# Masked graph attention, multi-head attention and a SiLU feed-forward layer

A Trainium2 kernel in raw Bass, and a series of changes to it. Each change is traced through the code, then its result is given.

Two attention passes and a feed-forward pass follow one another, each over 16 tiles of four 128-row blocks. SP issues the loads and stores, PE multiplies and transposes, ACT takes exponentials and copies PSUM out, DVE adds, reduces and evacuates, and Pool finishes the normalised rows. Most matrix operands are split into a `HIGH` and a `LOW` part, and products are summed over the three pairs in `PARTS`. In attention, scores go through `s_bank`, turned probabilities through `t_bank`, the next tile's projections through `j_bank` and the output through `o_bank`, while step n already scores block n + 1. Counting semaphores with values computed from the tile and block number order the engines.

## The inputs

The reference program's inputs, by name, type and shape:

~~~text
x: float32 [64, 128, 384]
adj: float32 [64, 128, 128]
L0_gnn_Wq: float32 [384, 384]
L0_gnn_Wk: float32 [384, 384]
L0_gnn_Wv: float32 [384, 384]
L0_gnn_bv: float32 [384]
L0_gnn_Wo: float32 [384, 384]
L0_gnn_bo: float32 [384]
L1_gnn_wq: float32 [384, 384]
L1_gnn_bq: float32 [384]
L1_gnn_wk: float32 [384, 384]
L1_gnn_bk: float32 [384]
L1_gnn_wv: float32 [384, 384]
L1_gnn_bv: float32 [384]
L1_gnn_wo: float32 [384, 384]
L1_gnn_bo: float32 [384]
L1_gnn_w1: float32 [384, 1536]
L1_gnn_b1: float32 [1536]
L1_gnn_w2: float32 [1536, 384]
L1_gnn_b2: float32 [384]
L1_gnn_alpha1: float32 [384]
L1_gnn_gamma1: float32 [384]
L1_gnn_alpha2: float32 [384]
L1_gnn_gamma2: float32 [384]
~~~

## The kernel

This version passes the check below. Parts that the changes do not touch are left out, as marked.

~~~python
from contextlib import ExitStack
import concourse.bass as bass
from concourse import mybir
F32 = mybir.dt.float32
F32R = mybir.dt.float32r
ALU = mybir.AluOpType
ACT = mybir.ActivationFunctionType
AX = mybir.AxisListType
P = 128
D = 384
DC = D // P
G = 4
TOK = G * P
HIGH, LOW = 0, 1
PARTS = [(HIGH, HIGH), (HIGH, LOW), (LOW, HIGH)]
LOWEST = -3.4028234663852886e38
LN_EPS = 1e-5
RMS_EPS = 1e-6
def at_least(eng, sem, value):
    if isinstance(value, int) and value <= 0:
        return
    eng.wait_ge(sem, value)
# ... lines 23 to 28 left out
def walk_tiles(eng, tiles, body):
    for p in range(2):
        body(p, 0, p)
    with eng.Fori(1, tiles // 2 - 1) as pair:
        for p in range(2):
            body(pair * 2 + p, pair, p)
    for p in range(2):
        body(tiles - 2 + p, tiles // 2 - 1, p)
def attention_pass(nc, tag, x_in, xT_in, adj_in, wq_in, wk_in, wv_in, wo_in, bq_in, bk_in, bv_in, bo_in,
                   alpha_in, gamma_in, out, heads, masked,
                   x_nat, x_loaded, x_ahead, ahead, stored, stored_before):
    B = x_in.shape[0]
    TILES = B // G
    DH = D // heads
    SCALE = float(D if masked else DH) ** -0.5
    HB = 4
    NB = heads // HB
    DHP = 32 if DH == 32 else 64
    OC = heads * DHP // P
    HPC = P // DHP
# ... lines 49 to 54 left out
    NBLK = len(blocks)
# ... lines 56 to 64 left out
    XS = 0 if given else DC
    USE = {"X": 0, "K": XS, "Q": XS + DC, "V": XS + 2 * DC}
    USES = XS + 2 * DC + G
    HIGHS = XS + 2 * DC
    XP = 2 if given else 1
    with ExitStack() as ctx:
        def sb(name, shape, dt=F32):
            return ctx.enter_context(nc.sbuf_tensor(f"{tag}_{name}", shape, dt))
        def sem(name):
            return ctx.enter_context(nc.semaphore(f"{tag}_{name}"))
# ... lines 75 to 107 left out
        stats = sb("stats", [P, 6])
        mean_var = sb("mean_var", [P, 2, 2])
        scalars = sb("scalars", [P, 4])
        minus_half = sb("minus_half", [P, 1])
        bank = ctx.enter_context(nc.psum_tensor(f"{tag}_bank", [P, 8, 512], F32))
        s_bank = bank[:, 0:NB, :]
        t_bank = bank[:, 3:5, :]
        j_bank = bank[:, 5:7, :]
        o_bank = bank[:, 7, :]
        w_loaded = [sem(f"w_loaded{i}") for i in range(4)]
        vectors_loaded = sem("vectors_loaded")
        bias_scaled = sem("bias_scaled")
        blk_zeroed = sem("blk_zeroed")
        zeroed = sem("zeroed")
# ... lines 122 to 124 left out
        xT_staged = [sem(f"xT_staged{i}") for i in range(2)]
        xT_loaded = [sem(f"xT_loaded{i}") for i in range(2)]
        xT_high = sem("xT_high")
        xT_low = sem("xT_low")
        adj_loaded = [sem(f"adj_loaded{i}") for i in range(2)]
        k_blk_loaded = [sem(f"k_blk_loaded{i}") for i in range(2)]
        j_ready = sem("j_ready")
        s_ready = sem("s_ready")
        t_ready = sem("t_ready")
        pv_ready = sem("pv_ready")
        op_ready = sem("op_ready")
        high_done = sem("high_done")
        exp_done = sem("exp_done")
# ... lines 138 to 164 left out
        FIRST = [("X", c) for c in range(XS)] + [(k, c) for k in "KQ" for c in range(DC)] + [("V", g) for g in range(G)]
        if given:
            EARLY = [[], [], [], []]
            BEFORE = [[("K", 0)], [("K", 2)], [("Q", 1), ("Q", 2)], [("V", 1)]]
            AFTER = [[("K", 1)], [("Q", 0)], [("V", 0)], [("V", 2), ("V", 3)]]
            EXPS = [{"start": 10, "pT": 12}] * G
        else:
            EARLY = [[("X", 0), ("X", 1)], [], [], []]
            BEFORE = [[("X", 2)], [("K", 2), ("Q", 0)], [("Q", 2), ("V", 0)], [("V", 2)]]
            AFTER = [[("K", 0), ("K", 1)], [("Q", 1)], [("V", 1)], [("V", 3)]]
            EXPS = [{("X", 1): 4, "pT": 8, ("K", 0): 12}, {"start": 5, ("K", 2): 9, "pT": 12},
                    {"start": 5, ("Q", 2): 8, "pT": 12}, {"start": 4, "pT": 12}]
        is_last = lambda t: isinstance(t, int) and t == TILES - 1
        block = ctx.enter_context(nc.Block())
        weights = [(stage[0], wk_in, w_qkv[1], 1.0), (stage[1], wq_in, w_qkv[0], SCALE),
                   (stage[2], wv_in, w_qkv[2], 1.0), (stage[3], wo_in, w_o, 1.0)]
        W_READY = {"K": 1, "Q": 2, "V": 3, "O": 4}
# ... lines 182 to 186 left out
        def _(sp):
# ... lines 188 to 190 left out
            def load_x(t, p):
                sp.dma_start(x_nat[:, p, :, :], x_v[bass.ds(t, 1)].rearrange("a p g d -> p (a g) d")).then_inc(x_loaded[p], 16)
            def stage_xT(t):
                sp.dma_start(x_nat[:, t, :, :].rearrange("p g d -> p (g d)"),
                             xT_v[t]).then_inc(xT_staged[t], 16)
# ... lines 196 to 200 left out
            def load_adj(t, p):
                sp.dma_start(adj[:, p, :, :], adj_v[bass.ds(t, 1)].rearrange("a p g d -> p (a g) d")).then_inc(adj_loaded[p], 16)
# ... lines 203 to 218 left out
            def store(t, g):
                n = t * G + g
                at_least_apart(sp, fin_ready, n + 1, sp_passed)
                sp.dma_start(out_v[bass.ds(t, 1), g].rearrange("a p d -> p (a d)"), o_nat[:, g % 2, :]).then_inc(stored[g % 2], 16)
# ... lines 223 to 228 left out
            for dst, src in columns:
                with nc.allow_non_contiguous_dma(reason="bias columns, 384 elements once"):
                    sp.dma_start(dst[:, :], src.rearrange("(c p) -> p c", p=P)).then_inc(vectors_loaded, 16)
            for dst, src in vectors:
                sp.dma_start(dst[:, :], src.rearrange("(a d) -> a d", a=1).to_broadcast([P, D])).then_inc(vectors_loaded, 16)
            load_w(2)
            load_adj(0, 0)
# ... lines 236 to 248 left out
            if given:
                for i in range(2):
                    sp.wait_ge(xT_low, (i + 1) * DC)
                    load_x(i, i)
            else:
                sp.wait_ge(w_low, 2)
                for done in stored_before:
                    sp.wait_ge(done, 16 * B // 2)
                load_x(1, 1)
            load_adj(1, 1)
            def tile(t, pair, p):
                for g in range(G):
                    if not (is_last(t) and g >= 2):
                        load_k_blk(t + (g + 2) // G, (p + (g + 2) // G) % 2, (g + 2) % G)
                    if is_last(t) and g == 2:
                        sp.wait_ge(xb_ready, (TILES - 1) * G)
                        for i in range(2):
                            sp.wait_ge(stored[i], 16 * (TILES - 1) * G // 2)
                        for dst, src, loaded in ahead:
                            sp.dma_start(dst, src).then_inc(loaded, 16)
                    more = not (isinstance(t, int) and t >= TILES - 2)
                    if g < DC and more and given:
                        load_xT(t, p, g)
                    if g == 3 and more:
                        at_least_apart(sp, xb_ready, (t + 1) * G, sp_passed)
                        load_x(t + 2, p)
                    if g == 3 and more:
                        at_least_apart(sp, s_read, (t * G + G) * NB, sp_passed)
                        load_adj(t + 2, p)
                    if g >= 2:
                        store(t, g - 2)
                    elif not (isinstance(t, int) and t == 0):
                        store(t - 1, g + 2)
            walk_tiles(sp, TILES, tile)
            store(TILES - 1, 2)
            store(TILES - 1, 3)
        @block.tensor
        def _(pe):
            def free_j(u):
                at_least(pe, j_done, u - 1)
            def have_xT(t):
                if given:
                    at_least(pe, xT_low, (t + 1) * DC)
                else:
                    at_least(pe, j_done, t * USES + XS)
            def project(t, pair, p, kind, i):
                u = t * USES + USE[kind] + i
                dst = j_bank[:, (p * USES + USE[kind] + i) % 2, :]
                if kind == "X":
                    if i == 0:
                        at_least(pe, x_loaded[p], 16 * (pair + 1))
                    free_j(u)
                    for g in range(G):
                        mm = pe.transpose(dst[:, g * P:(g + 1) * P], x_nat[:, p, g, i * P:(i + 1) * P], ident[:, :])
                elif kind in "QK":
                    have_xT(t)
                    free_j(u)
                    w = w_qkv["QK".index(kind)]
                    todo = [(c, a, b) for c in range(DC) for a, b in PARTS]
                    for k, (c, a, b) in enumerate(todo):
                        mm = pe.matmul(dst, w[:, a, c, i * P:(i + 1) * P], xT[:, p % XP, b, c, :],
                                       start=k == 0, stop=k == len(todo) - 1)
                else:
                    have_xT(t)
                    free_j(u)
                    todo = [(c, a, b) for c in range(DC) for a, b in PARTS]
                    for k, (c, a, b) in enumerate(todo):
                        mm = pe.matmul(dst[:, 0:D], xT[:, p % XP, a, c, i * P:(i + 1) * P], w_qkv[2][:, b, c, :],
                                       start=k == 0, stop=k == len(todo) - 1)
                mm.then_inc(j_ready, 1)
            def score(t, p, g):
                n = t * G + g
                at_least(pe, k_blk_loaded[g % 2], 16 * (HB if DH == 32 else NBLK) * (t * 2 + g // 2 + 1))
                at_least(pe, j_done, t * USES + USE["V"])
                for b in range(NB):
                    mine = [r for r in runs if r[3] // HB == b]
                    at_least(pe, s_read, (n - 1) * NB + b + 1)
                    for k, (c, i, m, h) in enumerate(mine):
                        for a, part in enumerate(PARTS):
                            col = (h % HB) * P
                            mm = pe.matmul(s_bank[:, b, col:col + m * P], qT[:, p, part[0], c, g * P:(g + 1) * P],
                                           k_blk[:, g % 2, part[1], i:i + m, :],
                                           start=k == 0 and a == 0, stop=k == len(mine) - 1 and a == 2,
                                           skip_group_check=len(mine) > 1)
                    mm.then_inc(s_ready, 1)
            def turn(t, g, banks):
                n = t * G + g
                for q in banks:
                    at_least(pe, probs_ready, n * NB + q + 1)
                    at_least(pe, pT_ready, n * NB + q - 1)
                    for j in range(HB):
                        mm = pe.transpose(t_bank[:, (NB * g + q) % 2, j * P:(j + 1) * P],
                                          probs[:, g % 2, q * HB + j, :], ident[:, :])
                    mm.then_inc(t_ready, 1)
            def attend(t, p, g):
                n = t * G + g
                at_least(pe, j_done, t * USES + USE["V"] + g + 1)
                at_least(pe, y_ready, n)
                for h in range(heads):
                    if h % HB == 0:
                        at_least(pe, pT_ready, n * NB + h // HB + 1)
                    r = (h % HPC) * DHP
                    c = h // HPC
                    mm = pe.matmul(o_bank[r:r + DHP, c * P:(c + 1) * P], v[:, p, g, h, :], pT[:, h, :],
                                   start=True, stop=True)
                mm.then_inc(pv_ready, 1)
            def output(t, g):
                n = t * G + g
                if isinstance(t, int) and t == 0 and g == 0:
                    pe.wait_ge(w_low, W_READY["O"])
                at_least(pe, o_low_done, n + 1)
                todo = [(c, a, b) for c in range(OC) for a, b in PARTS]
                for k, (c, a, b) in enumerate(todo):
                    mm = pe.matmul(o_bank[:, 0:D], oT[:, a, c, :], w_o[:, b, c, :],
                                   start=k == 0, stop=k == len(todo) - 1)
                mm.then_inc(op_ready, 1)
            pe.wait_ge(const_made, 2)
            for kind, i in FIRST:
# ... lines 367 to 371 left out
            def tile(t, pair, p):
                for g in range(G):
                    last = is_last(t)
                    if g < G - 1:
                        score(t, p, g + 1)
                    elif not last:
                        score(t + 1, 1 - p, 0)
                    if not last:
                        for kind, i in EARLY[g]:
                            project(t + 1, pair + p, 1 - p, kind, i)
                    if g > 0:
                        output(t, g - 1)
                    elif not (isinstance(t, int) and t == 0):
                        output(t - 1, G - 1)
                    if not last:
                        for kind, i in BEFORE[g]:
                            project(t + 1, pair + p, 1 - p, kind, i)
                    turn(t, g, range(0, 2))
                    if not last:
                        for kind, i in AFTER[g]:
                            project(t + 1, pair + p, 1 - p, kind, i)
                    turn(t, g, range(2, NB))
                    attend(t, p, g)
            walk_tiles(pe, TILES, tile)
            output(TILES - 1, G - 1)
        @block.scalar
        def _(act):
            def high_w(i):
                st, _, dst, scale = weights[i]
                act.wait_ge(w_loaded[i], 16 * (n_wo if i == 3 else 1))
                act.activation(dst[:, HIGH, :, :], st, ACT.Copy, scale=scale).then_inc(w_high, 1)
            def high(t, p, kind, i):
                at_least(act, j_ready, t * USES + USE[kind] + i + 1)
                src = j_bank[:, (p * USES + USE[kind] + i) % 2, :]
                if kind == "X":
                    op = act.activation(xT[:, 0, HIGH, i, :], src, ACT.Copy)
                else:
                    dst = (qT if kind == "Q" else kT)[:, p, HIGH, i, :]
                    if biased:
                        op = act.activation(dst, src, ACT.Identity, bias=(bqs_c if kind == "Q" else bk_c)[:, i:i + 1])
# ... lines 412 to 422 left out
                if h % HB == HB - 1:
                    op.then_inc(exp_done, 1)
            def copy_pT(t, g, q):
                n = t * G + g
                at_least(act, t_ready, n * NB + q + 1)
                act.activation(pT[:, q * HB:(q + 1) * HB, :].rearrange("p h k -> p (h k)"),
                               t_bank[:, (NB * g + q) % 2, :], ACT.Copy).then_inc(pT_ready, 1)
            def high_o(t, g):
                at_least(act, pv_ready, t * G + g + 1)
                act.activation(oT[:, HIGH, :, :].rearrange("p c k -> p (c k)"), o_bank[:, 0:OC * P],
                               ACT.Copy).then_inc(o_high_done, 1)
            def high_xT(pair, p, c):
                k = p * DC + c
                at_least(act, xT_loaded[k % 2], 16 * (pair * DC + k // 2 + 1))
                act.activation(xT[:, p, HIGH, c, :], xT_raw[:, k % 2, :], ACT.Copy).then_inc(xT_high, 1)
            def high_staged(i, c):
                act.wait_ge(xT_staged[i], 16)
                act.activation(xT[:, i, HIGH, c, :], x_nat[:, i, :, :].rearrange("p g d -> p (g d)")[:, c * TOK:(c + 1) * TOK],
                               ACT.Copy).then_inc(xT_high, 1)
            if given:
                high_w(0)
# ... lines 444 to 451 left out
            if biased:
                act.wait_ge(vectors_loaded, 16 * n_vectors)
                act.activation(bqs_c[:, :], bq_c[:, :], ACT.Copy, scale=SCALE).then_inc(bias_scaled, 1)
                act.wait_ge(bias_scaled, 1)
            for kind, i in FIRST:
# ... lines 457 to 466 left out
            def tile(t, pair, p):
                for g in range(G):
                    last = is_last(t)
                    nt, ng = (t, g + 1) if g < G - 1 else (t + 1, 0)
                    done = 0
                    def exps(mark):
                        nonlocal done
                        if not (last and g == G - 1):
                            upto = heads * EXPS[g].get(mark, 0) // 12
                            for h in range(done, upto):
                                exp(nt, ng, h)
                            done = max(done, upto)
                    def highs(uses):
                        for kind, i in uses:
                            if kind != "V" and not last:
                                high(t + 1, 1 - p, kind, i)
                            exps((kind, i))
                    if given and g > 0 and not (isinstance(t, int) and t >= TILES - 2):
                        high_xT(pair, p, g - 1)
                    exps("start")
                    highs(EARLY[g] + BEFORE[g])
                    for q in range(0, 2):
                        copy_pT(t, g, q)
                    exps("pT")
                    for q in range(2, NB):
                        copy_pT(t, g, q)
                    exps("pT end")
                    highs(AFTER[g])
                    high_o(t, g)
            walk_tiles(act, TILES, tile)
        @block.vector
        def _(dve):
            dve.memset(minus_half[:, :], -0.5).then_inc(zeroed, 1)
            if DHP != DH:
                dve.memset(stage[3], 0.0).then_inc(zeroed, 1)
            def low_w(i):
                st, _, dst, scale = weights[i]
                dve.wait_ge(w_high, i + 1)
                dve.scalar_tensor_tensor(out=dst[:, LOW, :, :], in0=st, scalar=scale,
                                         in1=dst[:, HIGH, :, :].bitcast(F32), op0=ALU.mult,
                                         op1=ALU.subtract).then_inc(w_low, 1)
            def evacuate(t, p, kind, i):
                u = t * USES + USE[kind] + i
                src = j_bank[:, (p * USES + USE[kind] + i) % 2, :]
                if kind == "V":
                    at_least(dve, j_ready, u + 1)
                    op = dve.tensor_tensor(v[:, p, i, :, 0:DH], src[:, 0:D].rearrange("p (h d) -> p h d", h=heads),
                                           bv_b[:, :].rearrange("p (h d) -> p h d", h=heads), ALU.add)
                else:
                    at_least(dve, high_done, t * HIGHS + USE[kind] + i + 1)
# ... lines 517 to 524 left out
                    else:
                        op = dve.tensor_tensor(dst, src, hi.bitcast(F32), ALU.subtract)
                op.then_inc(j_done, 1)
            def add_adjacency(t, pair, p, g):
                n = t * G + g
# ... lines 530 to 547 left out
            def largest(t, g):
                dve.tensor_reduce(row_abs[:, g % 2, :], scores[:, :, :], AX.X, ALU.max,
                                  apply_absolute_value=True).then_inc(abs_done, 1)
            def weigh(t, g):
                n = t * G + g
                at_least(dve, exp_done, (n + 1) * NB)
                dst = inv_sum if masked else weight
                dve.reciprocal(dst[:, g % 2, :], row_sum[:, g % 2, :]).then_inc(inv_ready if masked else weight_ready, 1)
                if masked:
                    at_least(dve, inv_ready, n + 1)
                    at_least(dve, abs_done, n + 1)
                    dve.scalar_tensor_tensor(out=weight[:, g % 2, :], in0=row_abs[:, g % 2, :], scalar=0.0,
                                             in1=inv_sum[:, g % 2, :], op0=ALU.is_gt,
                                             op1=ALU.mult).then_inc(weight_ready, 1)
# ... lines 562 to 567 left out
            def moments(t, g):
                n = t * G + g
                at_least(dve, y_ready, n + 1)
                dve.bn_stats(stats[:, :], y[:, g % 2, :]).then_inc(stats_ready, 1)
                at_least_apart(dve, stats_ready, n + 1, dve_passed)
                dve.bn_aggr(mean_var[:, g % 2, :], stats[:, :]).then_inc(mean_var_ready, 1)
# ... lines 574 to 578 left out
            def low_staged(i, c):
                dve.wait_ge(xT_high, i * DC + c + 1)
                dve.tensor_tensor(xT[:, i, LOW, c, :], x_nat[:, i, :, :].rearrange("p g d -> p (g d)")[:, c * TOK:(c + 1) * TOK],
                                  xT[:, i, HIGH, c, :].bitcast(F32), ALU.subtract).then_inc(xT_low, 1)
# ... lines 583 to 598 left out
                        dve.memset(v[:, :, :, :, DH:DHP].rearrange("p a g h d -> p (a g h) d"), 0.0).then_inc(zeroed, 1)
                evacuate(0, 0, kind, i)
                if (kind, i) == ("V", 0):
                    add_adjacency(0, 0, 0, 0)
            if masked:
                largest(0, 0)
            weigh(0, 0)
            low_w(3)
            for c in range(DC):
                if given:
                    low_staged(1, c)
            def tile(t, pair, p):
                for g in range(G):
                    last = is_last(t)
                    final = last and g == G - 1
                    nt, npair, np_, ng = (t, pair, p, g + 1) if g < G - 1 else (t + 1, pair + p, 1 - p, 0)
                    if not final:
                        add_adjacency(nt, npair, np_, ng)
                    if not last:
                        for kind, i in EARLY[g]:
                            evacuate(t + 1, 1 - p, kind, i)
                    if g > 0:
                        residual(t, p, g - 1)
                        moments(t, g - 1)
                    elif not (isinstance(t, int) and t == 0):
                        residual(t - 1, 1 - p, G - 1)
                    if not last:
                        for kind, i in BEFORE[g]:
                            evacuate(t + 1, 1 - p, kind, i)
                    if g == 0 and not (isinstance(t, int) and t == 0):
                        moments(t - 1, G - 1)
                    if masked and not final:
                        largest(nt, ng)
                    if not final and given:
                        weigh(nt, ng)
                    if not last:
                        for kind, i in AFTER[g]:
                            evacuate(t + 1, 1 - p, kind, i)
                    if not final and not given:
                        weigh(nt, ng)
                    low_o(t, g)
# ... lines 640 to 643 left out
        def _(pool):
# ... lines 645 to 652 left out
            STEPS = 5 if rms else 3
            def add_bo(t, pair, p, g):
                n = t * G + g
                if g == 0:
                    at_least(pool, x_loaded[p], 16 * (pair + 1))
                at_least(pool, y_ready, n - 1)
                pool.tensor_tensor(xb[:, g % 2, :], x_nat[:, p, g, :], bo_b[:, :], ALU.add).then_inc(xb_ready, 1)
# ... lines 660 to 667 left out
            def finish(t, g):
                n = t * G + g
                at_least(pool, mean_var_ready, n + 1)
                at_least_apart(pool, stored[g % 2], 16 * (t * 2 + g // 2), pool_passed)
                mean, var = mean_var[:, g % 2, 0:1], mean_var[:, g % 2, 1:2]
                done = n * STEPS
                if rms:
                    pool.tensor_tensor(scalars[:, 0:1], mean, mean, ALU.mult).then_inc(pool_step, 1)
                    at_least_apart(pool, pool_step, done + 1, pool_passed)
                    pool.tensor_scalar(scalars[:, 1:2], scalars[:, 0:1], var, RMS_EPS, ALU.add, ALU.add).then_inc(pool_step, 1)
                    done = done + 1
                else:
                    pool.tensor_scalar(scalars[:, 1:2], var, LN_EPS, None, ALU.add).then_inc(pool_step, 1)
                pool.wait_ge(pool_step, done + 1)
                pool.tensor_tensor(scalars[:, 2:3], scalars[:, 1:2], minus_half[:, :], ALU.pow).then_inc(pool_step, 1)
                at_least_apart(pool, pool_step, done + 2, pool_passed)
                if rms:
                    pool.tensor_tensor(o_nat[:, g % 2, :], y[:, g % 2, :], alpha_b[:, :], ALU.mult).then_inc(pool_step, 1)
                    at_least_apart(pool, pool_step, done + 3, pool_passed)
                    pool.tensor_scalar(o_nat[:, g % 2, :], o_nat[:, g % 2, :], scalars[:, 2:3], 1.0,
                                       ALU.mult, ALU.mult).then_inc(pool_step, 1)
                    at_least_apart(pool, pool_step, done + 4, pool_passed)
                    pool.tensor_tensor(o_nat[:, g % 2, :], o_nat[:, g % 2, :], gamma_b[:, :], ALU.add).then_inc(fin_ready, 1)
                else:
                    pool.tensor_scalar(scalars[:, 3:4], mean, scalars[:, 2:3], -1.0, ALU.mult, ALU.mult).then_inc(pool_step, 1)
                    at_least_apart(pool, pool_step, done + 3, pool_passed)
                    pool.tensor_scalar(o_nat[:, g % 2, :], y[:, g % 2, :], scalars[:, 2:3], scalars[:, 3:4],
                                       ALU.mult, ALU.add).then_inc(fin_ready, 1)
            def low_xT(t, p, c):
                at_least(pool, xT_high, (t + 2) * DC + c + 1)
                pool.tensor_tensor(xT[:, p, LOW, c, :], xT_raw[:, (p * DC + c) % 2, :], xT[:, p, HIGH, c, :].bitcast(F32),
                                   ALU.subtract).then_inc(xT_low, 1)
            normalise(0, 0)
            add_bo(0, 0, 0, 0)
            def tile(t, pair, p):
                for g in range(G):
                    if g > 0:
                        finish(t, g - 1)
                    elif not (isinstance(t, int) and t == 0):
                        finish(t - 1, G - 1)
                    if g < G - 1:
                        normalise(t, g + 1)
                        add_bo(t, pair, p, g + 1)
                    elif not is_last(t):
                        normalise(t + 1, 0)
                        add_bo(t + 1, pair + p, 1 - p, 0)
                    if given and g > 0 and not (isinstance(t, int) and t >= TILES - 2):
                        low_xT(t, p, g - 1)
            walk_tiles(pool, TILES, tile)
            finish(TILES - 1, G - 1)
def feed_forward_pass(nc, x_in, h_in, w1_in, b1_in, w2_in, b2_in, alpha_in, gamma_in, out,
                      x_nat, h_nat, h_loaded, first_piece, first_loaded, stored_before):
    TILES = x_in.shape[0] // G
    FF = w1_in.shape[1]
    FC = FF // P
    LAG = 2
    TURN = 6
    RING = 3
    with ExitStack() as ctx:
        def sb(name, shape, dt=F32):
            return ctx.enter_context(nc.sbuf_tensor(f"ff_{name}", shape, dt))
        def sem(name):
            return ctx.enter_context(nc.semaphore(f"ff_{name}"))
# ... lines 731 to 749 left out
        bank = ctx.enter_context(nc.psum_tensor("ff_bank", [P, 8, 512], F32))
# ... lines 751 to 787 left out
        PC = D // P
        PIECES = 2 * FC // PC
# ... lines 790 to 804 left out
        SPLIT = [-1, -1] + [PC * (i // 2 - 1) + i % 2 for i in range(2, PIECES)]
        vectors = [(b2_b, b2_in), (gamma_b, gamma_in), (alpha_b, alpha_in)]
        @block.sync
        def _(sp):
            def load_piece(i):
                if i >= len(stages):
                    sp.wait_ge(w_low, i - len(stages) + 1)
                st, _, src = pieces[i]
                sp.dma_start(st, src).then_inc(w_loaded[i], 16)
            def load_x(t):
                sp.dma_start(x_nat[:, :, :], x_v[bass.ds(t, 1)].rearrange("a p g d -> p (a g) d")).then_inc(x_loaded, 16)
            with nc.allow_non_contiguous_dma(reason="bias column, 1536 elements once"):
                sp.dma_start(b1_c[:, :], b1_in.rearrange("(c p) -> p c", p=P)).then_inc(b1_loaded, 16)
            for i in range(1, 4):
                load_piece(i)
            for dst, src in vectors:
                sp.dma_start(dst[:, :], src.rearrange("(a d) -> a d", a=1).to_broadcast([P, D])).then_inc(vectors_loaded, 16)
            for done in stored_before:
                sp.wait_ge(done, 16 * TILES * G // 2)
            load_x(0)
            for i in range(4, PIECES):
                load_piece(i)
            def load(t):
                sp.dma_start(h_nat[:, :, :], h_v[bass.ds(t, 1)].rearrange("a p g d -> p (a g) d")).then_inc(h_loaded, 16)
                load_x(t)
            def tile(t, pair, p):
                if not is_last(t):
                    at_least_apart(sp, hT_psum, (t + 1) * DC, sp_passed)
                    at_least_apart(sp, sums_ready, 2 * (t + 1), sp_passed)
                    load(t + 1)
                if not (isinstance(t, int) and t == 0):
                    at_least_apart(sp, fin_ready, t * G, sp_passed)
                    sp.dma_start(out_v[bass.ds(t - 1, 1)].rearrange("a p g d -> p (a g) d"), o_nat[:, :, :]).then_inc(stored, 16)
            walk_tiles(sp, TILES, tile)
            sp.wait_ge(fin_ready, TILES * G)
            sp.dma_start(out_v[TILES - 1], o_nat[:, :, :]).then_inc(stored, 16)
            sp.wait_ge(stored, 16 * TILES)
        @block.tensor
        def _(pe):
            def turn(t, p, c):
                if c == 0:
                    at_least(pe, h_loaded, 16 * (t + 1))
                at_least(pe, hT_low, t * DC + c - 1)
                for g in range(G):
                    mm = pe.transpose(x_bank[:, (p + c) % 2, g * P:(g + 1) * P], h_nat[:, g, c * P:(c + 1) * P], ident[:, :])
                mm.then_inc(hT_psum, 1)
            def first(t, p, m):
                if m == 0:
# ... lines 853 to 880 left out
            def tile(t, pair, p):
                for m in range(FC):
                    first(t, p, m)
                    if m >= LAG:
                        second(t, m - LAG)
                    elif not (isinstance(t, int) and t == 0):
                        second(t - 1, FC + m - LAG)
                    if TURN <= m < TURN + DC and not is_last(t):
                        turn(t + 1, 1 - p, m - TURN)
# ... lines 890 to 893 left out
        def _(act):
            def high_pieces(step):
                for i, (st, dst, _) in enumerate(pieces):
                    if SPLIT[i] == step:
                        act.wait_ge(w_loaded[i], 16)
                        act.activation(dst[:, HIGH], st, ACT.Copy).then_inc(w_high, 1)
            def high_hT(t, p, c):
                at_least(act, hT_psum, t * DC + c + 1)
                act.activation(hT[:, p, HIGH, c, :], x_bank[:, (p + c) % 2, :], ACT.Copy).then_inc(hT_high, 1)
            for c in range(DC):
                high_hT(0, 0, c)
            high_pieces(-1)
            act.wait_ge(b1_loaded, 16)
            def tile(t, pair, p):
                for m in range(FC):
                    n = t * FC + m
                    at_least(act, f_ready, n + 1)
                    at_least(act, g_low, n - 1)
                    act.activation(act_out[:, m % 2, :], f_bank[:, m % 2, :], ACT.Silu,
                                   bias=b1_c[:, m:m + 1]).then_inc(silu_done, 1)
                    at_least(act, silu_done, n + 1)
                    act.activation(gT[:, m % RING, HIGH, :], act_out[:, m % 2, :], ACT.Copy).then_inc(g_high, 1)
                    if isinstance(t, int) and t == 0:
                        high_pieces(m)
                    if TURN <= m < TURN + DC and not is_last(t):
                        high_hT(t + 1, 1 - p, m - TURN)
            walk_tiles(act, TILES, tile)
        @block.vector
        def _(dve):
            dve.memset(minus_half[:, :], -0.5).then_inc(const_made, 1)
            def low_pieces(step):
                for i, (st, dst, _) in enumerate(pieces):
                    if SPLIT[i] == step:
                        dve.wait_ge(w_high, i + 1)
                        dve.tensor_tensor(dst[:, LOW], st, dst[:, HIGH].bitcast(F32), ALU.subtract).then_inc(w_low, 1)
            def low_hT(t, p, c):
                at_least(dve, hT_high, t * DC + c + 1)
                dve.tensor_tensor(hT[:, p, LOW, c, :], x_bank[:, (p + c) % 2, :],
                                  hT[:, p, HIGH, c, :].bitcast(F32), ALU.subtract).then_inc(hT_low, 1)
            for c in range(DC):
                low_hT(0, 0, c)
            low_pieces(-1)
            def moments(src, which, g, ready, count, stats_done, done):
                at_least(dve, ready, count)
                dve.bn_stats(stats[:, which, g, :], src[:, g, :]).then_inc(stats_done, 1)
                at_least_apart(dve, stats_done, count, dve_passed)
                dve.bn_aggr(mean_var[:, which, g, :], stats[:, which, g, :]).then_inc(done, 1)
            def add_residual(t, p, g):
                at_least(dve, y_psum, t * G + g + 1)
                at_least(dve, sums_ready, 2 * t + 1)
                dve.tensor_tensor(y[:, g, :], y_bank[:, g, 0:D], hb[:, p, g, :], ALU.add).then_inc(y_ready, 1)
            def second_sum(t, p, g):
                at_least(dve, rms_ready, t + 1)
                at_least(dve, sums_ready, 2 * t + 2)
                at_least(dve, fin_ready, t * G)
                dve.scalar_tensor_tensor(out=z[:, g, :], in0=y[:, g, :], scalar=ms[:, 2, g:g + 1], in1=alpha_b[:, :],
                                         op0=ALU.mult, op1=ALU.mult).then_inc(y_scaled, 1)
                at_least(dve, y_scaled, t * G + g + 1)
                dve.tensor_tensor(z[:, g, :], z[:, g, :], xg[:, p, g, :], ALU.add).then_inc(z_ready, 1)
            def after(t, p, step):
                if step == 1:
                    for g in range(G):
                        add_residual(t, p, g)
                elif step == 2:
                    for g in range(G):
                        moments(y, 0, g, y_ready, t * G + g + 1, y_stats, y_moments)
                elif 4 <= step < 4 + G:
                    second_sum(t, p, step - 4)
                    moments(z, 1, step - 4, z_ready, t * G + step - 4 + 1, z_stats, z_moments)
            def tile(t, pair, p):
                for m in range(FC):
                    n = t * FC + m
                    at_least(dve, g_high, n + 1)
                    dve.tensor_tensor(gT[:, m % RING, LOW, :], act_out[:, m % 2, :],
                                      gT[:, m % RING, HIGH, :].bitcast(F32), ALU.subtract).then_inc(g_low, 1)
                    if isinstance(t, int) and t == 0:
                        low_pieces(m)
                    if TURN <= m < TURN + DC and not is_last(t):
                        low_hT(t + 1, 1 - p, m - TURN)
                    if not (isinstance(t, int) and t == 0):
                        after(t - 1, 1 - p, m)
            walk_tiles(dve, TILES, tile)
            for step in range(FC):
                after(TILES - 1, 1, step)
        @block.gpsimd
        def _(pool):
# ... lines 980 to 985 left out
            STEPS = 5
# ... lines 987 to 1013 left out
            def finish(t, g):
                mean = mean_var[:, 1, g, 0:1]
                at_least_apart(pool, stored, 16 * t, pool_passed)
                pool.tensor_scalar(ms[:, 5, g:g + 1], mean, ms[:, 4, g:g + 1], -1.0, ALU.mult, ALU.mult).then_inc(shift_ready, 1)
                at_least_apart(pool, shift_ready, t * G + g + 1, pool_passed)
                pool.tensor_scalar(o_nat[:, g, :], z[:, g, :], ms[:, 4, g:g + 1], ms[:, 5, g:g + 1],
                                   ALU.mult, ALU.add).then_inc(fin_ready, 1)
            sums(0, 0)
            def tile(t, pair, p):
                if not (isinstance(t, int) and t == 0):
                    norms(t - 1)
                    for g in range(G):
                        finish(t - 1, g)
                if isinstance(t, int) and t == 0:
                    pool.wait_ge(w_low, PIECES)
                if not is_last(t):
                    sums(t + 1, 1 - p)
# ... lines 1031 to 1034 left out
def build(nc, x, xT, adj, q0, k0, v0, bv0, o0, bo0, q1, bq1, k1, bk1, v1, bv1, o1, bo1,
          w1, b1, w2, b2, alpha1, gamma1, alpha2, gamma2, out):
    x1 = nc.dram_tensor("x1", x.shape, F32, kind="Internal").ap()
    h1 = nc.dram_tensor("h1", x.shape, F32, kind="Internal").ap()
    with ExitStack() as ctx:
        def sb(name, shape):
            return ctx.enter_context(nc.sbuf_tensor(name, shape, F32))
        def sem(name):
            return ctx.enter_context(nc.semaphore(name))
        x_nat = sb("x_nat", [P, 2, G, D])
        x_loaded = [[sem(f"x_loaded{a}{i}") for i in range(2)] for a in range(2)]
        x1_stored = [sem(f"x1_stored{i}") for i in range(2)]
        h1_stored = [sem(f"h1_stored{i}") for i in range(2)]
        ahead = [(x_nat[:, 0, :, :], x1[0:G].rearrange("g p d -> p g d"), x_loaded[1][0])]
        attention_pass(nc, "a0", x, xT, adj, q0, k0, v0, o0, None, None, bv0, bo0, None, None, x1, 12, True,
                       x_nat, x_loaded[0], False, ahead, x1_stored, ())
        h_nat = sb("h_nat", [P, G, D])
        w1_piece = sb("w1_piece", [P, DC, D])
        h_loaded = sem("h_loaded")
        piece_loaded = sem("piece_loaded")
        ahead = [(h_nat[:, :, :], h1[0:G].rearrange("g p d -> p g d"), h_loaded),
                 (w1_piece[:, :, :], w1.rearrange("(c p) n -> p c n", p=P)[:, :, 0:D], piece_loaded)]
        attention_pass(nc, "a1", x1, None, adj, q1, k1, v1, o1, bq1, bk1, bv1, bo1, alpha1, gamma1, h1, 8, False,
                       x_nat, x_loaded[1], True, ahead, h1_stored, x1_stored)
        feed_forward_pass(nc, x1, h1, w1, b1, w2, b2, alpha2, gamma2, out,
                          x_nat[:, 0, :, :], h_nat, h_loaded, w1_piece, piece_loaded, h1_stored)
_INS = ['x', 'x_turned', 'adj', 'L0_gnn_Wq', 'L0_gnn_Wk', 'L0_gnn_Wv', 'L0_gnn_bv', 'L0_gnn_Wo', 'L0_gnn_bo',
        'L1_gnn_wq', 'L1_gnn_bq', 'L1_gnn_wk', 'L1_gnn_bk', 'L1_gnn_wv', 'L1_gnn_bv', 'L1_gnn_wo', 'L1_gnn_bo',
        'L1_gnn_w1', 'L1_gnn_b1', 'L1_gnn_w2', 'L1_gnn_b2', 'L1_gnn_alpha1', 'L1_gnn_gamma1',
        'L1_gnn_alpha2', 'L1_gnn_gamma2']
_TURNED = ['L0_gnn_Wq', 'L0_gnn_Wk', 'L0_gnn_Wv', 'L0_gnn_Wo']
def kernel(**inputs):
# ... lines 1067 to 1072 left out
    for name in _INS:
# ... lines 1074 to 1076 left out
        args.append(nc.dram_tensor(f"in_{name}_dram", a.shape, _mybir.dt.from_np(a.dtype), kind="ExternalInput").ap())
    args.append(nc.dram_tensor("out_dram", (64, 128, 384), _mybir.dt.float32, kind="ExternalOutput").ap())
# ... lines 1079 to 1082 left out
~~~

## The check

Each version is built for the chip and then run in the instruction-level simulator with its race detector on. The run must end, and the outputs must be finite and agree with the reference within bounds. A version can fail by a data race (a PSUM bank conflict among them), a semaphore race, a deadlock, NaN or inf, wrong values, a read of memory that it has not written, or a refusal by the build. The simulator fills memory that was never written with NaN and refuses most reads of bytes that still belong to an earlier tile.

## Change 1, to the kernel above

~~~diff
--- before.py
+++ after.py
@@ -942,14 +942,16 @@
                 at_least(dve, y_psum, t * G + g + 1)
                 at_least(dve, sums_ready, 2 * t + 1)
                 dve.tensor_tensor(y[:, g, :], y_bank[:, g, 0:D], hb[:, p, g, :], ALU.add).then_inc(y_ready, 1)
+            def times_alpha(t, g):
+                at_least(dve, y_stats, t * G + g + 1)
+                dve.tensor_tensor(y[:, g, :], y[:, g, :], alpha_b[:, :], ALU.mult).then_inc(y_scaled, 1)
             def second_sum(t, p, g):
                 at_least(dve, rms_ready, t + 1)
                 at_least(dve, sums_ready, 2 * t + 2)
                 at_least(dve, fin_ready, t * G)
-                dve.scalar_tensor_tensor(out=z[:, g, :], in0=y[:, g, :], scalar=ms[:, 2, g:g + 1], in1=alpha_b[:, :],
-                                         op0=ALU.mult, op1=ALU.mult).then_inc(y_scaled, 1)
                 at_least(dve, y_scaled, t * G + g + 1)
-                dve.tensor_tensor(z[:, g, :], z[:, g, :], xg[:, p, g, :], ALU.add).then_inc(z_ready, 1)
+                dve.scalar_tensor_tensor(out=z[:, g, :], in0=y[:, g, :], scalar=ms[:, 2, g:g + 1], in1=xg[:, p, g, :],
+                                         op0=ALU.mult, op1=ALU.add).then_inc(z_ready, 1)
             def after(t, p, step):
                 if step == 1:
                     for g in range(G):
@@ -957,6 +959,9 @@
                 elif step == 2:
                     for g in range(G):
                         moments(y, 0, g, y_ready, t * G + g + 1, y_stats, y_moments)
+                elif step == 3:
+                    for g in range(G):
+                        times_alpha(t, g)
                 elif 4 <= step < 4 + G:
                     second_sum(t, p, step - 4)
                     moments(z, 1, step - 4, z_ready, t * G + step - 4 + 1, z_stats, z_moments)
~~~

The change multiplies `y` by `alpha_b` in place in a new `times_alpha` at step 3, and `second_sum` then scales by `ms` and adds `xg` in one instruction. Two things are to be checked: whether `alpha_b` is known to be loaded when `times_alpha` first reads it, and whether every reader of unscaled `y` has finished before `times_alpha` overwrites it.

`alpha_b` is filled by the third DMA of `for dst, src in vectors:` in SP's prologue. SP later issues `load(1)`, whose `h_nat` load spans 128 partitions and so uses all 16 DMA engines. The Trainium skill's page "DMA: Bandwidth & Descriptors" says that an engine's semaphore increment lands only after every earlier write of that engine. `turn(1, 1, 0)` waits for `h_loaded` at 32, the full count of the first two `h_nat` loads. `hT_psum`, `high_hT` and `hT_high` carry that to `low_hT(1, 1, 0)` in DVE's tile 0. `times_alpha(0, g)` runs in tile 1, so `alpha_b` is in place.

`bn_stats` reads unscaled `y` at step 2 and adds 1 to `y_stats` per block; `bn_aggr` works from `stats`. `times_alpha(t, g)` at step 3 waits for `t * G + g + 1`, the count that this block's `bn_stats` brings. The other printed reader, `second_sum`, now wants scaled rows. It starts at step 4 and waits for `y_scaled` at `t * G + g + 1`, raised by `times_alpha`.

Verdict: it passes the check.

Result: the version passed the check.

## Change 2, to the kernel above

~~~diff
--- before.py
+++ after.py
@@ -111,8 +111,8 @@
         minus_half = sb("minus_half", [P, 1])
         bank = ctx.enter_context(nc.psum_tensor(f"{tag}_bank", [P, 8, 512], F32))
         s_bank = bank[:, 0:NB, :]
-        t_bank = bank[:, 3:5, :]
-        j_bank = bank[:, 5:7, :]
+        JB = 7 - NB
+        j_bank = bank[:, NB:7, :]
         o_bank = bank[:, 7, :]
         w_loaded = [sem(f"w_loaded{i}") for i in range(4)]
         vectors_loaded = sem("vectors_loaded")
@@ -284,25 +284,26 @@
             store(TILES - 1, 3)
         @block.tensor
         def _(pe):
-            def free_j(u):
-                at_least(pe, j_done, u - 1)
+            def free_j(t, k):
+                last = k - JB if k >= JB else max(j for j in range(USES) if j % JB == k % JB) - USES
+                at_least(pe, j_done, t * USES + last + 1)
             def have_xT(t):
                 if given:
                     at_least(pe, xT_low, (t + 1) * DC)
                 else:
                     at_least(pe, j_done, t * USES + XS)
             def project(t, pair, p, kind, i):
-                u = t * USES + USE[kind] + i
-                dst = j_bank[:, (p * USES + USE[kind] + i) % 2, :]
+                k_use = USE[kind] + i
+                dst = j_bank[:, (USE[kind] + i) % JB, :]
                 if kind == "X":
                     if i == 0:
                         at_least(pe, x_loaded[p], 16 * (pair + 1))
-                    free_j(u)
+                    free_j(t, k_use)
                     for g in range(G):
                         mm = pe.transpose(dst[:, g * P:(g + 1) * P], x_nat[:, p, g, i * P:(i + 1) * P], ident[:, :])
                 elif kind in "QK":
                     have_xT(t)
-                    free_j(u)
+                    free_j(t, k_use)
                     w = w_qkv["QK".index(kind)]
                     todo = [(c, a, b) for c in range(DC) for a, b in PARTS]
                     for k, (c, a, b) in enumerate(todo):
@@ -310,7 +311,7 @@
                                        start=k == 0, stop=k == len(todo) - 1)
                 else:
                     have_xT(t)
-                    free_j(u)
+                    free_j(t, k_use)
                     todo = [(c, a, b) for c in range(DC) for a, b in PARTS]
                     for k, (c, a, b) in enumerate(todo):
                         mm = pe.matmul(dst[:, 0:D], xT[:, p % XP, a, c, i * P:(i + 1) * P], w_qkv[2][:, b, c, :],
@@ -331,13 +332,13 @@
                                            start=k == 0 and a == 0, stop=k == len(mine) - 1 and a == 2,
                                            skip_group_check=len(mine) > 1)
                     mm.then_inc(s_ready, 1)
-            def turn(t, g, banks):
-                n = t * G + g
-                for q in banks:
+            def turn(t, g):
+                n = t * G + g
+                for q in range(NB):
                     at_least(pe, probs_ready, n * NB + q + 1)
-                    at_least(pe, pT_ready, n * NB + q - 1)
+                    at_least(pe, s_read, (min(n + 2, B) if isinstance(n, int) else n + 2) * NB)
                     for j in range(HB):
-                        mm = pe.transpose(t_bank[:, (NB * g + q) % 2, j * P:(j + 1) * P],
+                        mm = pe.transpose(s_bank[:, q, j * P:(j + 1) * P],
                                           probs[:, g % 2, q * HB + j, :], ident[:, :])
                     mm.then_inc(t_ready, 1)
             def attend(t, p, g):
@@ -386,11 +387,10 @@
                     if not last:
                         for kind, i in BEFORE[g]:
                             project(t + 1, pair + p, 1 - p, kind, i)
-                    turn(t, g, range(0, 2))
+                    turn(t, g)
                     if not last:
                         for kind, i in AFTER[g]:
                             project(t + 1, pair + p, 1 - p, kind, i)
-                    turn(t, g, range(2, NB))
                     attend(t, p, g)
             walk_tiles(pe, TILES, tile)
             output(TILES - 1, G - 1)
@@ -402,7 +402,7 @@
                 act.activation(dst[:, HIGH, :, :], st, ACT.Copy, scale=scale).then_inc(w_high, 1)
             def high(t, p, kind, i):
                 at_least(act, j_ready, t * USES + USE[kind] + i + 1)
-                src = j_bank[:, (p * USES + USE[kind] + i) % 2, :]
+                src = j_bank[:, (USE[kind] + i) % JB, :]
                 if kind == "X":
                     op = act.activation(xT[:, 0, HIGH, i, :], src, ACT.Copy)
                 else:
@@ -426,7 +426,7 @@
                 n = t * G + g
                 at_least(act, t_ready, n * NB + q + 1)
                 act.activation(pT[:, q * HB:(q + 1) * HB, :].rearrange("p h k -> p (h k)"),
-                               t_bank[:, (NB * g + q) % 2, :], ACT.Copy).then_inc(pT_ready, 1)
+                               s_bank[:, q, :], ACT.Copy).then_inc(pT_ready, 1)
             def high_o(t, g):
                 at_least(act, pv_ready, t * G + g + 1)
                 act.activation(oT[:, HIGH, :, :].rearrange("p c k -> p (c k)"), o_bank[:, 0:OC * P],
@@ -485,12 +485,9 @@
                         high_xT(pair, p, g - 1)
                     exps("start")
                     highs(EARLY[g] + BEFORE[g])
-                    for q in range(0, 2):
+                    for q in range(NB):
                         copy_pT(t, g, q)
                     exps("pT")
-                    for q in range(2, NB):
-                        copy_pT(t, g, q)
-                    exps("pT end")
                     highs(AFTER[g])
                     high_o(t, g)
             walk_tiles(act, TILES, tile)
@@ -507,7 +504,7 @@
                                          op1=ALU.subtract).then_inc(w_low, 1)
             def evacuate(t, p, kind, i):
                 u = t * USES + USE[kind] + i
-                src = j_bank[:, (p * USES + USE[kind] + i) % 2, :]
+                src = j_bank[:, (USE[kind] + i) % JB, :]
                 if kind == "V":
                     at_least(dve, j_ready, u + 1)
                     op = dve.tensor_tensor(v[:, p, i, :, 0:DH], src[:, 0:D].rearrange("p (h d) -> p h d", h=heads),
~~~

The change drops `t_bank`, lets `turn` write its transposes into `s_bank`, and gives the freed PSUM banks to `j_bank`, now indexed modulo `JB`. Two things are to be checked: whether scores and transposes in `s_bank` overwrite each other only after `add_adjacency` or `copy_pT` has read them, and whether `free_j` waits for the last use of the same `j_bank` slot across tiles.

In step n PE runs `score` for block n + 1, then `turn`, then `attend`. `turn` waits for `s_read` at `(n + 2) * NB`, every bank of blocks 0 to n + 1, before its transposes replace block n + 1's scores; `min(n + 2, B)` caps the last block at 64. That wait can be met, since DVE's step n opens with `add_adjacency` on block n + 1. `copy_pT` follows `t_ready` and raises `pT_ready`. `attend` needs that up to `n * NB + NB`, and block n + 2's `score` comes after it, so the transposes have been read.

`project`, `high` and `evacuate` all index `(USE[kind] + i) % JB`. In the first pass `JB` = 4 and `USES` = 10: uses 0 to 3 wait for uses 8, 9, 6, 7 of the tile before, and use k >= 4 waits for k - 4. In the second, `JB` = 5 and `USES` = 13: uses 0 to 4 wait for 10, 11, 12, 8, 9. `evacuate` raises `j_done` in that use order, behind `high_done` where ACT reads too, so each slot is empty.

Verdict: it passes the check.

Result: the version passed the check.

## Change 3, on top of change 2

~~~diff
--- before.py
+++ after.py
@@ -323,7 +323,7 @@
                 at_least(pe, j_done, t * USES + USE["V"])
                 for b in range(NB):
                     mine = [r for r in runs if r[3] // HB == b]
-                    at_least(pe, s_read, (n - 1) * NB + b + 1)
+                    at_least(pe, pT_ready, (n - 2) * NB + b + 1)
                     for k, (c, i, m, h) in enumerate(mine):
                         for a, part in enumerate(PARTS):
                             col = (h % HB) * P
~~~

In `score`, the wait on `s_read` for block n-1 is replaced by a wait on `pT_ready` for block n-2. Two things are to be checked: whether from block 2 on PE's waits cover the reads of `s_bank` by both `add_adjacency` and `copy_pT`, and whether block 1 is written to `s_bank` only after `add_adjacency` has read block 0.

`score` for block n opens PE's step n - 1, after `turn` and `attend` of block n - 2. That `turn` waited for `s_read` at `n * NB`, every bank of blocks 0 to n - 1. The new line adds `pT_ready` at `(n - 2) * NB + b + 1`, raised when `copy_pT` has read bank b. From block 2 on both readers are covered.

For block 1 in the first pass, `NB` = 3 and the value is -2, -1, 0, so `at_least` returns without a wait. Block 1's `score` stands ahead of `turn(0, 0)`, so no `s_read` wait has come yet. `score` itself asks for `j_done` at `USE["V"]` = 6. With `JB` = 4 the V uses 6 to 9 have `last` 2 to 5, so their projections ask for at most 6 as well.

DVE reaches 6 at `evacuate` of `("Q", 2)`. It then evacuates `("V", 0)`, and only after that does `add_adjacency(0, 0, 0, 0)` read block 0. PE's first matmul of block 1 can write `s_bank` bank 0 during that read, a collision in one bank.

Verdict: it fails with a data race.

Result: the version failed with a data race.

~~~text
PsumBankConflict: PSUM bank conflict (core 0): PE WRITE(a0_bank) and the earlier DVE READ(a0_bank) both use PSUM bank 0, partitions 0-31, and nothing orders them: the earlier instruction is DVE instruction #21 and engine PE is only synchronized with DVE instructions through #13. Two engines may not access one 2048-byte PSUM bank within the same 32-partition quadrant at the same time, reads included and whether or not their bytes overlap (here partitions 0-127 on DVE and 0-127 on PE): the bank is one single-ported RAM per partition and the hardware does not arbitrate. On trn2 the NEFF runs to completion and NRT reports TRAINIUM_NC_ERROR_TYPE_PSUM_COLLISION (NRT_EXEC_COMPLETED_WITH_ERR, code 1004), a colliding read can return corrupted data and a colliding Activation or DVE write is mostly dropped; measured for every pairing of a PE write, an Activation read or write and a DVE read or write in one block, clean across quadrants and across banks. Order the two with a semaphore wait, or put them on different banks. (neuron-cc's scheduler fences such pairs, in a pass concourse does not run; Tile serializes the accesses to each PSUM bank.)
[cut]
~~~

## Change 4, on top of change 2

~~~diff
--- before.py
+++ after.py
@@ -169,8 +169,8 @@
             AFTER = [[("K", 1)], [("Q", 0)], [("V", 0)], [("V", 2), ("V", 3)]]
             EXPS = [{"start": 10, "pT": 12}] * G
         else:
-            EARLY = [[("X", 0), ("X", 1)], [], [], []]
-            BEFORE = [[("X", 2)], [("K", 2), ("Q", 0)], [("Q", 2), ("V", 0)], [("V", 2)]]
+            EARLY = [[("X", 0), ("X", 1), ("X", 2)], [], [], []]
+            BEFORE = [[], [("K", 2), ("Q", 0)], [("Q", 2), ("V", 0)], [("V", 2)]]
             AFTER = [[("K", 0), ("K", 1)], [("Q", 1)], [("V", 1)], [("V", 3)]]
             EXPS = [{("X", 1): 4, "pT": 8, ("K", 0): 12}, {"start": 5, ("K", 2): 9, "pT": 12},
                     {"start": 5, ("Q", 2): 8, "pT": 12}, {"start": 4, "pT": 12}]
@@ -323,7 +323,9 @@
                 at_least(pe, j_done, t * USES + USE["V"])
                 for b in range(NB):
                     mine = [r for r in runs if r[3] // HB == b]
-                    at_least(pe, s_read, (n - 1) * NB + b + 1)
+                    if isinstance(n, int) and n == 1:
+                        pe.wait_ge(s_read, b + 1)
+                    at_least(pe, pT_ready, (n - 2) * NB + b + 1)
                     for k, (c, i, m, h) in enumerate(mine):
                         for a, part in enumerate(PARTS):
                             col = (h % HB) * P
@@ -599,11 +601,11 @@
                     add_adjacency(0, 0, 0, 0)
             if masked:
                 largest(0, 0)
-            weigh(0, 0)
             low_w(3)
             for c in range(DC):
                 if given:
                     low_staged(1, c)
+            weigh(0, 0)
             def tile(t, pair, p):
                 for g in range(G):
                     last = is_last(t)
@@ -698,6 +700,8 @@
             add_bo(0, 0, 0, 0)
             def tile(t, pair, p):
                 for g in range(G):
+                    if given and g > 0 and not (isinstance(t, int) and t >= TILES - 2):
+                        low_xT(t, p, g - 1)
                     if g > 0:
                         finish(t, g - 1)
                     elif not (isinstance(t, int) and t == 0):
@@ -708,8 +712,6 @@
                     elif not is_last(t):
                         normalise(t + 1, 0)
                         add_bo(t + 1, pair + p, 1 - p, 0)
-                    if given and g > 0 and not (isinstance(t, int) and t >= TILES - 2):
-                        low_xT(t, p, g - 1)
             walk_tiles(pool, TILES, tile)
             finish(TILES - 1, G - 1)
 def feed_forward_pass(nc, x_in, h_in, w1_in, b1_in, w2_in, b2_in, alpha_in, gamma_in, out,
~~~

The change moves `("X", 2)` into `EARLY`, `low_xT` ahead of `finish`, and `weigh(0, 0)` behind `low_staged`, and makes `score` wait on `pT_ready`, with `s_read` for block 1 alone. Two things are to be checked: whether the moved steps' waits can be met without work now queued behind them, and whether `score` overwrites `s_bank` only after `add_adjacency` and `copy_pT` have read it.

For `("X", 2)`, `JB` = 5 gives `last` = 12 - 13, so PE waits for `j_done` at `13 * (t + 1)`. That is tile t's `("V", 3)`, which DVE evacuated before tile t began; `output`, now behind it, is not needed. DVE's `evacuate` of it, now ahead of `residual` in step n, needs `high`. ACT reaches that after `high_o` of block n - 1, whose `attend` asked for `y_ready` at n - 1, raised in DVE's step n - 1, and after exponentials of block n + 1, whose `add_adjacency` opens DVE's step n.

`low_xT` in step n needs `high_xT`, first in ACT's step n. SP asked for its data in step n - 1, having issued stores only through block n - 4, and Pool has finished through n - 2. `finish` of n - 1 serves the store in SP's step n + 1. `low_w(3)` and `low_staged(1, c)`, now ahead of `weigh(0, 0)`, need `w_high` and `xT_high`. ACT's `tile` calls neither `high_w` nor `high_staged`, so both come before any `copy_pT`.

In `score`, block 1 waits for `s_read` at `b + 1`, block 0's read of bank b, and no transpose precedes it. From block 2, `turn` of block n - 2 has waited for `s_read` at `n * NB`, which covers `add_adjacency` through block n - 1. `pT_ready` at `(n - 2) * NB + b + 1` covers `copy_pT`'s read of bank b.

Verdict: it passes the check.

Result: the version passed the check.

## Change 5, on top of change 2

~~~diff
--- before.py
+++ after.py
@@ -323,7 +323,9 @@
                 at_least(pe, j_done, t * USES + USE["V"])
                 for b in range(NB):
                     mine = [r for r in runs if r[3] // HB == b]
-                    at_least(pe, s_read, (n - 1) * NB + b + 1)
+                    if isinstance(n, int) and n == 1:
+                        pe.wait_ge(s_read, b + 1)
+                    at_least(pe, pT_ready, (n - 2) * NB + b + 1)
                     for k, (c, i, m, h) in enumerate(mine):
                         for a, part in enumerate(PARTS):
                             col = (h % HB) * P
~~~

In `score`, a wait on `pT_ready` for block n-2 replaces the wait on `s_read` for block n-1, which stays for block 1 alone. Two things are to be checked: whether the `s_read` wait in `turn` orders `score` behind `add_adjacency`'s read of block n-1 from block 2 on, and whether the `pT_ready` count covers `copy_pT`'s last read of the same `s_bank` bank.

`score` for block n opens PE's step n - 1, so `turn` of block n - 2 stands before it on the same queue. There `turn` waits for `s_read` at `(n - 2 + 2) * NB` = `n * NB`, every bank of blocks 0 to n - 1; for block 2 with `NB` = 3 that is 6. PE cannot reach `score` of block n before `add_adjacency` has read block n - 1. Block 1 has no `turn` in front of it. It lies in tile 0, where `walk_tiles` passes plain integers, so `pe.wait_ge(s_read, b + 1)` is emitted and covers bank b of block 0.

Bank b last held the transposes that `turn` of block n - 2 wrote with `q` = b. `copy_pT` reads `s_bank[:, q, :]` and brings `pT_ready` to `(n - 2) * NB + q + 1`, exactly the awaited count. `turn` of block n - 1 comes after this `score`, so no later copy can be pending. For block 1 the value is `-NB + b + 1`, at most 0, and `at_least` returns; no transpose has been written yet.

Verdict: it passes the check.

Result: the version passed the check.
